# A change to a kernel

A Trainium2 kernel in raw Bass. Each change is traced through the code before it is run; then its result is given, and at the end why.

## The inputs

From the reference program:

~~~python
kernel_name = 'mk_xattn_seq_d4_seqx_r8_592f67'
~~~

The reference program's inputs, by name, type and shape:

~~~text
x: float32 [32, 64, 256]
ctx_2048: float32 [32, 64, 256]
mask_BxS2_ik0: int32 [32, 64]
mask_BxS2_bf1: bool [32, 64]
L0_xattn_ln1_scale: float32 [256]
L0_xattn_ln1_offset: float32 [256]
L0_xattn_wq1: float32 [256, 2048]
L0_xattn_bq1: float32 [2048]
L0_xattn_wk1: float32 [256, 2048]
L0_xattn_bk1: float32 [2048]
L0_xattn_wv1: float32 [256, 2048]
L0_xattn_bv1: float32 [2048]
L0_xattn_wo1: float32 [2048, 256]
L0_xattn_bo1: float32 [256]
L0_xattn_bias_k1: float32 [1, 1, 16, 128]
L0_xattn_bias_v1: float32 [1, 1, 16, 128]
L0_xattn_ln2_scale: float32 [256]
L0_xattn_ln2_offset: float32 [256]
L0_xattn_wq2: float32 [256, 2048]
L0_xattn_bq2: float32 [2048]
L0_xattn_wk2: float32 [256, 2048]
L0_xattn_bk2: float32 [2048]
L0_xattn_wv2: float32 [256, 2048]
L0_xattn_bv2: float32 [2048]
L0_xattn_wo2: float32 [2048, 256]
L0_xattn_bo2: float32 [256]
L0_xattn_bias_k2: float32 [1, 1, 16, 128]
L0_xattn_bias_v2: float32 [1, 1, 16, 128]
L0_xattn_ln_mlp_scale: float32 [256]
L0_xattn_ln_mlp_offset: float32 [256]
L0_xattn_w_fc1: float32 [256, 1024]
L0_xattn_b_fc1: float32 [1024]
L0_xattn_w_fc2: float32 [1024, 256]
L0_xattn_b_fc2: float32 [256]
L1_xattn_q_w: float32 [256, 256]
L1_xattn_q_b: float32 [256]
L1_xattn_kv_w: float32 [256, 512]
L1_xattn_kv_b: float32 [512]
L1_xattn_out_w: float32 [256, 256]
L1_xattn_out_b: float32 [256]
L1_xattn_postnorm_w: float32 [256]
L1_xattn_mlp_w1: float32 [256, 1024]
L1_xattn_mlp_b1: float32 [1024]
L1_xattn_mlp_w2: float32 [1024, 256]
L1_xattn_mlp_b2: float32 [256]
L2_xattn_ln1_w: float32 [256]
L2_xattn_ln1_b: float32 [256]
L2_xattn_q_w: float32 [256, 256]
L2_xattn_q_b: float32 [256]
L2_xattn_k_w: float32 [256, 256]
L2_xattn_k_b: float32 [256]
L2_xattn_v_w: float32 [256, 256]
L2_xattn_v_b: float32 [256]
L2_xattn_cproj_w: float32 [256, 256]
L2_xattn_cproj_b: float32 [256]
L2_xattn_ln2_w: float32 [256]
L2_xattn_ln2_b: float32 [256]
L2_xattn_fc_w: float32 [256, 1024]
L2_xattn_fc_b: float32 [1024]
L2_xattn_proj_w: float32 [1024, 256]
L2_xattn_proj_b: float32 [256]
L3_xattn_Wg: float32 [32, 64]
L3_xattn_bg: float32 [32]
L3_xattn_Wtheta: float32 [32, 64]
L3_xattn_btheta: float32 [32]
L3_xattn_Wphi: float32 [32, 64]
L3_xattn_bphi: float32 [32]
L3_xattn_Wz: float32 [64, 32]
L3_xattn_bz: float32 [64]
L3_xattn_gamma: float32 [64]
L3_xattn_beta: float32 [64]
~~~

## The kernel

This version passes the check below. Parts that the changes do not touch are left out, as marked.

~~~python
import math
from contextlib import ExitStack
import numpy as np
import concourse.bass as bass
from concourse import mybir
from concourse.alu_op_type import AluOpType as ALU
F32 = mybir.dt.float32
F32R = mybir.dt.float32r
I32 = mybir.dt.int32
U8 = mybir.dt.uint8
BF16 = mybir.dt.bfloat16
ACT = mybir.ActivationFunctionType
AX = mybir.AxisListType
P = 128
NB, SEQ, D = 32, 64, 256
TOK = NB * SEQ
TILES = TOK // P
KT = D // P
FF = 4 * D
FT = FF // P
CH = 512
NCH = TOK // CH
# ... lines 23 to 27 left out
NHP = H0 // 2
UPP = 2 * NCH
# ... lines 30 to 61 left out
def build(nc, wpack, ctxT, ctx_tok, x_in, mask1, mask2, cols_in, rows_in, vb_in, out, spill):
    ctx = ExitStack()
    with ctx:
        def sb(name, cols, dt=F32):
            return ctx.enter_context(nc.sbuf_tensor(name, [P, cols], dt))
        def semaphore(name):
            return ctx.enter_context(nc.semaphore(name))
        owned = {e: [] for e in ("pe", "act", "dve", "pool")}
        def stages(owner, ahead, names):
            got = []
            for name in names.split():
                s = Stage(semaphore(name), ahead)
# ... lines 74 to 77 left out
        def cut(t, k):
            return t.rearrange("p (k n) -> p k n", k=k)
# ... lines 80 to 91 left out
        split_arena = sb("split_arena", 4096, F32R)
# ... lines 93 to 96 left out
        ps = ctx.enter_context(nc.psum_tensor("ps", [P, 8, 512], F32))
# ... lines 98 to 107 left out
        def row(name):
            return rows[:, ROWS.index(name), :]
        ident = col("ident", 0, P)
        s_cols, s_rows, s_ctx, s_raw, s_vb, s_mask, s_spill, s_back, s_out = (
            semaphore("s_" + s) for s in "cols rows ctx raw vb mask spill back out".split())
        s_x = [semaphore(f"s_x{c}") for c in range(NCH)]
        def settled(e):
            e.sem_inc(s_turn, 1)
        s_turn = semaphore("s_turn")
        def split3(e, dst, lhs, rhs, start, stop):
            for n, (a, b) in enumerate(((0, 0), (0, 1), (1, 0))):
                last = e.matmul(dst, lhs[a], rhs[b], start=start and n == 0, stop=stop and n == 2,
                                skip_group_check=True)
# ... lines 121 to 146 left out
        def split_act(e, n, b, nth, pair):
# ... lines 148 to 151 left out
            for k in range(F_PIECES):
                a = slice(k * PACK // F_PIECES, (k + 1) * PACK // F_PIECES)
                e.activation(W[b][0][:, a], raw[:, a], ACT.Copy).then_inc(f_hi.sem, 1)
        (f_lo,) = (s.phase(NPACK * F_PIECES) for s in stages("", 0, "f_lo"))
        def piece_act(e, n, nth, k):
            a = slice(k * PACK // F_PIECES, (k + 1) * PACK // F_PIECES)
            e.wait_ge(s_raw, n * 16 + 16)
            e.activation(W[n % 2][0][:, a], raw[:, a], ACT.Copy).then_inc(f_hi.sem, 1)
        def piece_dve(e, n, nth, k):
            a = slice(k * PACK // F_PIECES, (k + 1) * PACK // F_PIECES)
            e.wait_ge(f_hi.sem, f_hi.at(nth * F_PIECES + k))
            e.tensor_tensor(W[n % 2][1][:, a], raw[:, a], W[n % 2][0][:, a].bitcast(F32), ALU.subtract).then_inc(f_lo.sem, 1)
            if k == F_PIECES - 1:
                e.wait_ge(f_lo.sem, piece(nth, k))
                e.wait_ge(w_lo.sem, w_lo.at(n - 1))
                e.sem_inc(w_lo.sem, 1)
        def piece(nth, k):
            return f_lo.at((nth - 4) * F_PIECES + k)
        def split_dve(e, n, b, nth, pair=False):
# ... lines 171 to 200 left out
        def context_act(e):
            e.wait_ge(s_ctx, 16)
            for k in range(KT):
                e.activation(cT[0][:, k, :], ctxraw[:, k, :], ACT.Copy).then_inc(c_hi.sem, 1)
# ... lines 205 to 220 left out
        class Parts:
            def __init__(self, pe, act, dve, pool):
                self.pe, self.act, self.dve, self.pool = pe, act, dve, pool
        class Norm:
# ... lines 225 to 234 left out
            def split(self, e, c, l=0):
                e.wait_ge(self.s["lo"].sem, self.s["lo"].at(l * (NCH * KT) + c * KT + (KT - 1)))
            def dve(self, e, c, l=0):
                self.dve_stats(e, c, l)
                self.dve_x(e, c, l)
# ... lines 240 to 283 left out
            def dve_lo(self, e, c, l=0):
                for k in range(KT):
                    e.wait_ge(self.s["hi"].sem, self.s["hi"].at((l * NCH + c) * KT + k))
                    e.tensor_tensor(hT[1][:, k, bass.ds(c * CH, CH)], tn[:, k, :],
                                                      hT[0][:, k, bass.ds(c * CH, CH)].bitcast(F32), ALU.subtract).then_inc(self.s["lo"].sem, 1)
            def pool(self, e, c, row=None, l=0):
                self.pool_pow(e, c, l)
                self.pool_row(e, c, row, l)
            def pool_pow(self, e, c, l=0):
                g = l * NCH + c
                if self.kind != "none":
                    e.wait_ge(self.s["var"].sem, self.s["var"].at(g))
                    e.tensor_tensor(r0, vare, minus_half, ALU.pow).then_inc(self.s["pow"].sem, 1)
            def pool_row(self, e, c, row, l=0):
                g = l * NCH + c
                if row is not None:
                    e.wait_ge(self.s["x"].sem, self.s["x"].at(g))
                    settled(e)
                    xs = x_sb[:, bass.ds(c * TPC, TPC), :]
                    e.tensor_tensor(xs, xs, each(row, TPC), ALU.add).then_inc(self.x_plus.sem, 1)
            def pe(self, e, c, banks, l=0):
                g = l * NCH + c
                e.wait_ge(self.s["x"].sem, self.s["x"].at(g))
                e.wait_ge(self.s["ev"].sem, self.s["ev"].at(g * KT - 1))
                for k in range(KT):
                    for j in range(TPC):
                        ins = e.transpose(ps[:, banks[k], j * P:(j + 1) * P], xn[:, j, k * P:(k + 1) * P], ident)
                    ins.then_inc(self.s["T"].sem, 1)
# ... lines 312 to 316 left out
            def act(self, e, c, banks, l=0):
                for part in range(2 * KT):
                    self.act_part(e, c, banks, part, l)
            def act_part(self, e, c, banks, part, l=0):
# ... lines 321 to 327 left out
                else:
                    e.wait_ge(s["ev"].sem, s["ev"].at(g * KT + k))
                    e.activation(hT[0][:, k, bass.ds(c * CH, CH)], tn[:, k, :], ACT.Copy).then_inc(s["hi"].sem, 1)
# ... lines 331 to 342 left out
        BQ, BK, BV, BS, BT, BO, BW = 0, 1, 2, (3, 4), 5, 6, 7
# ... lines 344 to 348 left out
        class Step:
# ... lines 350 to 356 left out
            def pack(self, w):
                n = self.l * NHP + w
                return w_lo.at(n if self.i is None else self.i * 2 + n)
        def pe_step(e, z):
            t = z.t
            if z.live(0):
# ... lines 363 to 365 left out
                e.wait_ge(A["kb"].sem, z.at(A["kb"], 0))
# ... lines 367 to 371 left out
                ins.then_inc(A["S"].sem, 1)
            if z.i is None and t in NORM_STEP:
                e.wait_ge(A["pt"].sem, z.at(A["pt"], -2))
                norm0.pe(e, NORM_STEP[t], NB0_HEAD, z.l)
            if z.live(1):
                u = t + 1
                w, c, hd = u // UPP, u % UPP // 2, u % 2
                if u % UPP == 0:
                    e.wait_ge(w_lo.sem, z.pack(w))
# ... lines 381 to 392 left out
            if z.live(-1):
                b = (t - 1) % 2
                e.wait_ge(A["nrm"].sem, z.at(A["nrm"], -1))
                e.wait_ge(A["pt"].sem, z.at(A["pt"], -2))
# ... lines 397 to 413 left out
            if z.live(-1):
                u = t - 1
                e.wait_ge(A["pt"].sem, z.at(A["pt"], -1))
# ... lines 417 to 438 left out
        def act_step(e, z):
# ... lines 440 to 447 left out
            if z.live(1):
                u = t + 1
                b = u % 2
                if u % UPP == 0:
                    e.wait_ge(w_lo.sem, z.pack(u // UPP))
                e.wait_ge(A["S"].sem, z.at(A["S"], -1))
# ... lines 454 to 456 left out
                e.activation(ks[b][:, :, 0:SEQ], cut(ps[:, BK, :], BPC), ACT.Identity, bias=head_col(u, 1)).then_inc(A["ke"].sem, 1)
            if z.live(-1):
# ... lines 459 to 463 left out
                e.activation(pts[u % 2][SEQ:P, :, SEQ:P], src[:, :, SEQ:P], ACT.Copy).then_inc(A["pt"].sem, 1)
# ... lines 465 to 470 left out
        def dve_step(e, z):
            t = z.t
            if z.live(1):
                u = t + 1
                if u % UPP == 0:
                    e.wait_ge(w_lo.sem, z.pack(u // UPP))
                e.wait_ge(A["S"].sem, z.at(A["S"], -1))
                e.tensor_copy(ks[u % 2][:, :, SEQ:KEYS0], each(head_col(u, 2), BPC)).then_inc(A["kb"].sem, 1)
# ... lines 479 to 481 left out
                e.wait_ge(A["S"].sem, z.at(A["S"], 0))
# ... lines 483 to 486 left out
            if z.live(-4):
# ... lines 488 to 493 left out
                e.tensor_tensor(xs, cut(ps[:, BW, :], 2), xs, ALU.add).then_inc(A["acc"].sem, 1)
# ... lines 495 to 514 left out
        def run_units(e, step, l, head, tail):
            lead, turn, drain = 5, 2 * UPP, 4
# ... lines 517 to 523 left out
            for t in range(lead + trips * turn, UNITS + drain):
# ... lines 525 to 561 left out
        def nothing(e, t=None):
# ... lines 563 to 585 left out
        def out_row(l):
            return rows[:, bass.ds(l, 1), :].rearrange("p a d -> p (a d)")
        def pool_attend(e):
# ... lines 589 to 593 left out
            e.tensor_tensor(xs, xs, each(row("bo1"), TPC), ALU.add).then_inc(norm0.x_plus.sem, 1)
# ... lines 595 to 609 left out
                chunk(e, NCH - 1, False, True)
            return run
        M = dict(zip("W1 W2".split(), stages("pe", 2, "m_W1 m_W2")))
        M |= zip("gel gh".split(), stages("act", 2, "m_gel m_gh"))
# ... lines 614 to 622 stand in the diff
            pack = (2 * NHP, 2 * NHP + 3, 2 * NHP + 6)[which]
            w1 = [w.rearrange("p (q k n) -> p q k n", k=KT, n=D) for w in W[pack % 2]]
            w2 = [cut(w, FT) for w in W[(pack + 1) % 2]]
            base = x_sb if residual is None else residual
            nth = None if seam is None else next(FAST)
            banks = (6, 7)
            def norm_work(engine, f, c, first):
# ... lines 630 to 641 left out
            def dve(e, c, first, last):
                if first and which == 0:
                    split_dve(e, pack + 1, (pack + 1) % 2, 3)
                for f in range(FT):
                    g = c * FT + f
# ... lines 647 to 652 stand in the diff
                        {"stats": n.dve_stats, "x": n.dve_x, "lo": n.dve_lo}[part](e, m, turn)
                    if last and seam is not None and f in (2, 4, 6):
                        piece_dve(e, seam, nth, f // 2 - 1)
                e.wait_ge(s["W2"].sem, s["W2"].at(c * FT + (FT - 1)))
                e.wait_ge(xr.sem, xr.at(c + x0))
                rt = base[:, bass.ds(c * TPC, TPC), :]
                e.tensor_tensor(x_sb[:, bass.ds(c * TPC, TPC), :],
                                              ps[:, 2:4, :].rearrange("p b (t d) -> p (b t) d", d=D), rt, ALU.add).then_inc(s["res"].sem, 1)
                if last and seam is not None:
                    piece_dve(e, seam, nth, F_PIECES - 1)
            @by_chunks
            def act(e, c, first, last):
                if first and which == 0:
                    split_act(e, pack + 1, (pack + 1) % 2, 3, False)
                for f in range(FT):
                    g = c * FT + f
                    e.wait_ge(s["W1"].sem, s["W1"].at(g))
                    e.wait_ge(s["gl"].sem, s["gl"].at(g - 2))
                    e.activation(gelu[:, f % 2, :], ps[:, f % 2, :], func, bias=col(f"fb{which}", f)).then_inc(s["gel"].sem, 1)
# ... lines 672 to 677 stand in the diff
                        e.wait_ge(s["W1"].sem, s["W1"].at((NCH - 1) * FT + f))
                        piece_act(e, seam, nth, f // 2)
            @by_chunks
            def pool(e, c, first, last):
                if first and which == 0:
                    for j in range(1, NCH):
                        norm.pool(e, j, row(out_row), l)
                if residual is not None:
                    rt = base[:, bass.ds(c * TPC, TPC), :]
                    settled(e)
                    e.tensor_tensor(rt, rt, each(row(out_row), TPC), ALU.add).then_inc(xr.sem, 1)
                if not (first and which == 0):
                    n, m = (norm, NCH - 1) if first else (nxt, c - 1)
                    if n is not None:
                        n.pool(e, m, n.row)
# ... lines 693 to 698 left out
            def start(e):
                norm.split(e, 0, l)
                e.wait_ge(w_lo.sem, w_lo.at(pack))
# ... lines 702 to 704 left out
            def pe(e, c, first, last):
                for f in range(FT):
                    if first and f == 0:
                        pass
                    elif f + 1 < FT:
                        up(e, c, f + 1)
                    elif not last:
                        norm.split(e, c + 1, l)
                        up(e, c + 1, 0)
                    if first and which == 0 and f == 0:
                        e.wait_ge(w_lo.sem, w_lo.at(pack + 1))
                    if first and which and f % 2 == 0:
                        e.wait_ge(f_lo.sem, piece(2 * which + 3, f // 2))
                    e.wait_ge(s["gl"].sem, s["gl"].at(c * FT + f))
                    if f == 0:
                        e.wait_ge(s["res"].sem, s["res"].at(c - 1))
                    for j in range(TPC):
                        ins = split3(e, ps[:, 2 + j // 2, j % 2 * D:(j % 2 + 1) * D],
# ... lines 723 to 728 stand in the diff
                        e.wait_ge(s["W1"].sem, s["W1"].at(NCH * FT - 1))
                        e.sem_inc(w_used.sem, 1)
                if last:
                    e.wait_ge(s["W2"].sem, s["W2"].at(NCH * FT - 1))
                    e.sem_inc(w_used.sem, 1)
            return s, start, Parts(pe, act, dve, pool)
        G = H1 // 2
# ... lines 736 to 741 stand in the diff
                self.at, self.number, self.emptied, self.ahead, self.bank = {}, {}, {}, {}, {}
                self.total = {self.ON_ACT: 0, self.ON_DVE: 0}
                self.newest = {}
# ... lines 745 to 754 stand in the diff
                        if use[0] != "norm":
                            self.number[use] = len(self.number) + 1
# ... lines 757 to 763 stand in the diff
            NU = NB // UB
            UH = HT // SEQ // UB
            NS = KT * UB
            NH = NB * SEQ // HT
            pack = 2 * NHP + 2 + 3 * (layer - 1)
# ... lines 769 to 777 stand in the diff
                arena, [2 * KT * 4 * P, G * P, 2 * G * P, 2 * 2 * 4 * D, NB // 4 * SEQ // 2, KT * HT, 2 * KT * 4 * nk] + [UB * KT * SEQ] * 2)
            raw_mask = t[:, 0:NB // 4 * SEQ].bitcast(I32) if own else arena[:, ARENA - P:].bitcast(U8)
            kv = [cut(a, KT) for a in carve(split_arena[:, 8 * D:], [KT * 4 * P] * 2)]
            qz = [cut(a, 8) for a in carve(qz, [KT * 4 * P] * 2)]
            qz = [a.rearrange("p (k u) (h n) -> p k u h n", k=KT, h=2) for a in qz]
            kT = [a.rearrange("p (k u n) -> p k u n", k=KT, u=4) for a in carve(kT, [KT * 4 * nk] * 2)]
            nv = 4 if own else 2
            v = [[cut(a, 4) for a in carve(b, [4 * D] * 2)] for b in carve(v, [2 * 4 * D] * 2)]
            t = [cut(a, G) for a in carve(t, [G * P] * 2)]
            pt = cut(pt, G)
            maskb = maskb.bitcast(BF16)
            pick = carve(small[:, 72:72 + 2 * PW], [PW] * 2)
# ... lines 790 to 793 left out
            asp = [[cut(split_arena[:, (2 * r + i) * D:(2 * r + i + 1) * D], KT) for i in range(2)] for r in range(2)]
            slots = Slots()
            slots.put(-1, ("q", 0), ("kc", 0), *([("kh", 0)] if own else []))
            slots.put(0, ("v", 0, 0), ("row",), *([("v", 0, 1)] if own else [("q", 1)]))
            for u in range(NU + 2):
# ... lines 799 to 801 left out
                if own:
                    if more and (u == 1 if nh == 1 else r == 0):
                        slots.put(u, ("q", nh), ("kc", nh))
                    if u % 2 == 1 and u >= 3:
                        slots.put(u, ("out", (u - 3) // 2))
                    if more and (u == 2 if nh == 1 else r == 1):
                        slots.put(u, ("kh", nh))
                    if more and r in (2, 3):
                        slots.put(u, ("v", nh, r - 2))
                    if u in (2, 3):
                        slots.put(u, ("norm", norm, NCH - 1, u - 2))
# ... lines 813 to 828 stand in the diff
            def out_of(use):
                if use[0] == "norm":
                    return use[1].s["ev"].sem, use[1].s["ev"].at(use[2] * KT + use[3])
                return (A_out if use[0] in slots.ON_ACT else V_out), slots.emptied[use]
            def bank_of(use):
                return ps[:, slots.bank[use], :]
            def weights(e, k):
                e.wait_ge(f_lo.sem, piece(nth_pack - 1, k))
# ... lines 837 to 843 stand in the diff
                    use[1].pe_half(e, use[2], slots.bank[use], use[3])
                    return
                h = use[1] if use[0] != "row" else None
                if use[0] in ("q", "kc", "kh"):
# ... lines 848 to 857 left out
                elif use[0] == "v":
                    if h == 0:
                        weights(e, 2)
                    if own:
                        e.wait_ge(kv_done, h + 1)
                    for m in range(2):
                        r = use[2] * 2 + m
                        i = h * nv + r
                        for k in range(KT):
                            if own:
                                lhs = [x[:, k, r * P:(r + 1) * P] for x in kv]
                            else:
                                lhs = [x[:, k, i * P:(i + 1) * P] for x in cT]
# ... lines 871 to 878 left out
                else:
                    e.wait_ge(lo_done, 2 * h + 2 if own else h + 1)
# ... lines 881 to 883 left out
                ins.then_inc(J_in, 1)
            def pe_scores(e, u):
                h, r = u // UH, u % UH
                if r == 0:
                    e.wait_ge(q_mask, h + 1)
                    e.wait_ge(*out_of(("kh" if own else "kc", h)))
                if u == 0:
                    e.wait_ge(mask_ready, layer)
                    e.wait_ge(before.sem, before.at(NCH - 1))
# ... lines 893 to 901 left out
                for k in range(KT):
                    for b in range(UB):
                        for j in range(G // KT):
                            at, rows_j = k * P + b * nk, slice(PW * j, PW * (j + 1))
                            ins = e.matmul(ps[:, j, at:at + nk],
                                           qz[h % 2][rows_j, k, r * UB + b, :, :].rearrange("p h n -> p (h n)"),
                                           kT[h % 2][rows_j, k, r * UB + b, :], start=False, stop=True, skip_group_check=True)
                ins.then_inc(S_done, 1)
            def pe_transpose(e, u):
                e.wait_ge(exp_done, u + 1)
# ... lines 912 to 963 stand in the diff
                if use[0] == "norm":
                    b = (slots.bank[use],) * KT
                    use[1].act_part(e, use[2], b, use[3])
                    use[1].act_part(e, use[2], b, KT + use[3])
                if use[0] not in slots.ON_ACT:
                    return
                h, bank = use[1], bank_of(use)
                e.wait_ge(J_in, number[use])
                if use[0] == "q":
                    if h:
                        e.wait_ge(q_mask, h)
                    for m in range(KT):
                        ins = e.activation(qp[:, m, :], bank[:, m * HT:(m + 1) * HT], ACT.Identity, bias=col(qb, m))
                elif use[0] == "v":
                    i = use[2]
                    if h >= 2:
                        e.wait_ge(P_done, (h - 1) * UH)
# ... lines 981 to 987 left out
                else:
                    if h >= 2:
                        e.wait_ge(S_done, (h - 1) * UH)
# ... lines 991 to 994 left out
                ins.then_inc(A_out, 1)
            def load_mask(e):
                for j in range(G // KT):
                    e.dma_start(raw_mask[PW * j:PW * j + 4, :], mask.rearrange("(i b) s -> i (b s)", i=4)).then_inc(s_mask, 16)
            def act(e):
                for use in uses_of[-1]:
                    act_use(e, use)
                e.activation(spare, col("one"), ACT.Exp)
                if own:
                    e.wait_ge(before.sem, before.at(NCH - 1))
                    e.dma_start(spill.rearrange("(t p) d -> p t d", p=P), x_sb).then_inc(s_spill, 16)
                for u in range(NU + 1):
                    if 1 <= u <= NU:
                        e.wait_ge(T_done, u)
                        if u > 1:
                            e.wait_ge(P_done, u - 1)
                        e.activation(pt, ps[:, BT[0]:BT[0] + 2, :].rearrange("p b (g n) -> p (b g) n", n=P), ACT.Copy).then_inc(p_copied, 1)
                    for use in uses_of[u][:1]:
                        act_use(e, use)
# ... lines 1014 to 1035 stand in the diff
                bank = bank_of(use)
                e.wait_ge(J_in, number[use])
                if use[0] == "row":
                    ins = e.tensor_tensor(brow, bank[:, 0:D], row(out_row), ALU.add)
                else:
                    p = use[1]
                    if p % 4 == 0:
                        e.wait_ge(x_bias, 1 + p // 4)
                    ins = e.tensor_tensor(x_sb[:, p, :], bank[:, 0:D], x_sb[:, p, :], ALU.add)
                ins.then_inc(V_out, 1)
            def dve_lo(e, w):
                p, part = (w // 2, slice(w % 2 * SEQ, (w % 2 + 1) * SEQ)) if own else (w, slice(0, P))
                e.wait_ge(hi_done, w + 1)
                e.tensor_tensor(asp[p % 2][1][:, :, part], cut(o[:, 0:KT * UB * SEQ], KT),
                                asp[p % 2][0][:, :, part].bitcast(F32), ALU.subtract).then_inc(lo_done, 1)
            def dve(e):
# ... lines 1052 to 1056 left out
                e.tensor_copy(bvs[0], col(vb, 0, KT)).then_inc(b_split, 1)
                e.wait_ge(b_split, 1)
                e.tensor_tensor(bvs[1], col(vb, 0, KT), bvs[0].bitcast(F32), ALU.subtract).then_inc(b_split, 1)
                e.wait_ge(sel_done, 1)
                e.tensor_copy(sel, sel32)
# ... lines 1062 to 1068 stand in the diff
                        cells = ps[:, 0:G // KT, 0:KT * P].rearrange("p j (g n) -> p j g n", n=nk)
                        e.wait_ge(S_done, u + 1)
                        if u:
                            e.wait_ge(sub_done, u)
                        e.tensor_reduce(mx[u % 2], cells, axis=AX.X, op=ALU.max).then_inc(max_done, 1)
                        e.wait_ge(max_done, u + 1)
                        if u >= 2:
                            e.wait_ge(T_done, u - 1)
# ... lines 1077 to 1087 stand in the diff
                        e.wait_ge(inv_done, w + 1)
                        if w:
                            e.wait_ge(lo_done, w)
                        e.tensor_tensor(o[:, 0:UB * KT * SEQ].rearrange("p (k b n) -> p b k n", b=UB, k=KT),
# ... lines 1092 to 1097 stand in the diff
                        norm.dve_x(e, NCH - 1)
                    if u == 4:
                        norm.dve_lo(e, NCH - 1)
                    step, first = (8, 9) if own else (4, 5)
                    for c in range(NCH - 1):
                        at = first + step * c
                        if u == at:
                            e.wait_ge(*out_of(("out", 4 * c + 3)))
                            nxt.dve_stats(e, c)
                        if u == at + 1:
                            nxt.dve_x(e, c)
                        if u == at + (7 if own else 3):
# ... lines 1110 to 1116 stand in the diff
                ins.then_inc(v_zero, 1)
                for h in range(NH):
                    if own:
                        if h:
                            e.wait_ge(*out_of(("v", h - 1, 1)))
# ... lines 1122 to 1128 left out
                        ins.then_inc(kv_done, 1)
                    e.wait_ge(*out_of(("q", h)))
                    if h == 0:
                        e.wait_ge(before.sem, before.at(NCH - 1))
                    if h >= 2:
                        e.wait_ge(S_done, (h - 1) * UH)
# ... lines 1135 to 1137 left out
                    ins.then_inc(q_mask, 1)
                    if h == 0:
                        norm.pool_pow(e, NCH - 1)
                        e.wait_ge(*out_of(("row",)))
                        if own:
                            e.wait_ge(s_spill, 16)
                    if h % 2 == 0:
                        c = h // 2
                        e.wait_ge(norm.s["x"].sem, norm.s["x"].at(c))
                        xs = x_sb[:, c * TPC:(c + 1) * TPC, :]
                        e.tensor_tensor(xs, xs, each(brow, TPC), ALU.add).then_inc(x_bias, 1)
# ... lines 1149 to 1165 stand in the diff
                                                 stages("dve", 4, "z_mx z_neg z_pe z_rec z_ge z_we z_st"))}
        Z |= {k: v.phase(TILES) for k, v in zip("xc nrm".split(), stages("pool", 4, "z_xc z_nrm"))}
        (z_c,) = (s.phase(16) for s in stages("", 0, "z_c"))
        (z_o,) = (s.phase(NCH) for s in stages("", 0, "z_o"))
# ... lines 1170 to 1172 left out
        s_ct = [semaphore(f"s_ct{b}") for b in range(2)]
# ... lines 1174 to 1190 left out
        def z_pe(e, z):
            t = z.t
            if z.live(-2):
                b = t % 2
                e.wait_ge(Z["nrm"].sem, z.at(Z["nrm"], -2))
                e.wait_ge(Z["pt"].sem, z.at(Z["pt"], -3))
# ... lines 1197 to 1216 left out
            if z.live(1):
# ... lines 1218 to 1220 left out
                e.wait_ge(s_ct[b], turns if z.i is None else z.i * (16 * NZ // 2) + turns)
# ... lines 1222 to 1229 left out
            if z.live(-2):
                e.wait_ge(Z["pt"].sem, z.at(Z["pt"], -2))
                e.wait_ge(Z["ye"].sem, z.at(Z["ye"], -3))
                for jh in range(2):
                    for a in range(2):
                        ins = e.matmul(ps[a * CI:(a + 1) * CI, 6, 0:D], gx[(t - 2) % 4][:, jh, a * CI:(a + 1) * CI],
                                       fT[:, (2 * a + jh) * D:(2 * a + jh + 1) * D], start=jh == 0, stop=jh == 1,
                                       skip_group_check=True)
                ins.then_inc(Z["Y"].sem, 1)
        def z_act(e, z):
            t = z.t
            if z.live(-2):
                e.wait_ge(Z["T"].sem, z.at(Z["T"], -2))
                e.wait_ge(Z["Y"].sem, z.at(Z["Y"], -3))
                e.activation(cut(fT, 2), ps[:, 4:6, :], ACT.Copy).then_inc(Z["pt"].sem, 1)
# ... lines 1245 to 1253 left out
            if z.live(-2):
                e.wait_ge(Z["Y"].sem, z.at(Z["Y"], -2))
                e.wait_ge(Z["wy"].sem, z.at(Z["wy"], -4))
                e.activation(yT[(t - 2) % 2][0:2 * CI, :], ps[0:2 * CI, 6, 0:D], ACT.Copy).then_inc(Z["ye"].sem, 1)
        def z_dve(e, z):
# ... lines 1259 to 1267 left out
            if z.live(1):
# ... lines 1269 to 1274 left out
                e.tensor_tensor(gx[(t + 1) % 4], cut(ps[:, 1, 0:4 * CI], 2), each(row("bg")[:, 0:2 * CI], 2), ALU.add).then_inc(Z["ge"].sem, 1)
# ... lines 1276 to 1297 left out
        def run_tiles(e, step):
            lead, drain = 4, 3
# ... lines 1300 to 1305 left out
            for t in range(lead + NZ * trips, TILES + drain):
                step(e, Tile(t, None))
        def sp_context(e):
            e.wait_ge(mlp2["res"].sem, mlp2["res"].at(NCH - 1))
# ... lines 1310 to 1315 left out
        def act_tiles(e):
            e.wait_ge(mlp2["res"].sem, mlp2["res"].at(NCH - 1))
# ... lines 1318 to 1322 left out
        def pool_tiles(e):
            e.wait_ge(mlp2["res"].sem, mlp2["res"].at(NCH - 1))
# ... lines 1325 to 1327 left out
        def dve_tiles(e):
            run_tiles(e, z_dve)
            lower = slice(0, SEQ)
            count = [0]
            def then(ins):
                ins.then_inc(z_c.sem, 1)
                e.wait_ge(z_c.sem, z_c.at(count[0]))
                count[0] += 1
            e.wait_ge(Z["st"].sem, Z["st"].at(TILES - 1))
# ... lines 1337 to 1374 left out
        def pe_program(e):
# ... lines 1376 to 1382 left out
            narrow2_part.pe(e)
            mlp2_part.pe(e)
            pe_tiles(e)
        def act_program(e):
            begin(e, "act")
            act_attend(e)
# ... lines 1389 to 1395 stand in the diff
            mlp2_part.act(e)
            act_tiles(e)
        def dve_program(e):
# ... lines 1399 to 1406 left out
        def pool_program(e):
# ... lines 1408 to 1411 left out
            e.wait_ge(s_back, 16)
# ... lines 1413 to 1422 left out
def kernel(**inputs):
# ... lines 1424 to 1450 left out
    vb = np.stack([np.concatenate(p) for p in pairs])
    consts = np.zeros((P, NCOL), np.float32)
    def put(name, *vectors):
        blocks = [a.reshape(-1, P).T if a.ndim == 1 else a for a in vectors]
        block = np.concatenate(blocks, axis=1)
        consts[:block.shape[0], COLS[name][0]:COLS[name][0] + block.shape[1]] = block
# ... lines 1457 to 1473 left out
    for name, w in (("bth", "btheta"), ("bph", "bphi"), ("bz", "bz"), ("gam", "gamma"), ("bet", "beta")):
        put(name, np.tile(v[f3 + w], 2)[:, None])
# ... lines 1476 to 1501 left out
    spill = nc.dram_tensor("spill", (TOK, D), F32, kind="Internal").ap()
# ... lines 1503 to 1505 left out
~~~

## The check

Each version is built for the chip and then run in the instruction-level simulator with its race detector on. The run must end, and the outputs must be finite and agree with the reference within bounds. A version can fail by a data race, a semaphore race, a deadlock, NaN or inf, wrong values, a read of memory that it has not written, or a refusal by the build. The simulator fills memory that was never written with NaN and refuses most reads of bytes that still belong to an earlier tile.

## Change 1, to the kernel above

~~~diff
--- before.py
+++ after.py
@@ -614,9 +614,9 @@
         M |= zip("gl res".split(), stages("dve", 2, "m_gl m_res"))
         gelu, resid = arena[:, 0:2 * CH], cut(arena[:, 2 * CH:2 * CH + TILES * D], TILES)
         gelu = cut(gelu, 2)
-        gsp = [[split_arena[:, (2 * b + i) * CH:(2 * b + i + 1) * CH] for i in range(2)] for b in range(2)]
+        gsp = [[split_arena[:, 4 * D + (2 * b + i) * CH:4 * D + (2 * b + i + 1) * CH] for i in range(2)] for b in range(2)]
         (r_plus,) = stages("pool", 2, "r_plus")
-        def mlp(which, func, norm, nxt, out_row, residual, seam):
+        def mlp(which, func, norm, nxt, out_row, residual, seam, front=None):
             s = {k: v.phase(NCH * (1 if k == "res" else FT)) for k, v in M.items()}
             xr, x0 = (r_plus.phase(NCH), 0) if residual is not None else (norm.x_plus, 2 * NCH if which == 0 else 0)
             l = 2 if which == 0 else 0
@@ -647,6 +647,8 @@
                     e.wait_ge(s["gh"].sem, s["gh"].at(g))
                     e.wait_ge(s["W2"].sem, s["W2"].at(g - 2))
                     e.tensor_tensor(gsp[f % 2][1], gelu[:, f % 2, :], gsp[f % 2][0].bitcast(F32), ALU.subtract).then_inc(s["gl"].sem, 1)
+                    if first and f == 0 and front is not None:
+                        front.last.dve(e)
                     for n, part, m, turn in norm_work("dve", f, c, first):
                         if part == "stats" and not first:
                             e.wait_ge(s["res"].sem, s["res"].at(m))
@@ -672,6 +674,8 @@
                     e.wait_ge(s["gel"].sem, s["gel"].at(g))
                     e.wait_ge(s["W2"].sem, s["W2"].at(g - 2))
                     e.activation(gsp[f % 2][0], gelu[:, f % 2, :], ACT.Copy).then_inc(s["gh"].sem, 1)
+                    if first and f == 0 and front is not None:
+                        front.last.act(e)
                     for n, part, m, turn in norm_work("act", f, c, first):
                         n.act_part(e, m, banks, part, turn)
                     if last and seam is not None and f % 2:
@@ -723,6 +727,8 @@
                                      [g[:, j * P:(j + 1) * P] for g in gsp[f % 2]],
                                      [w[:, f, :] for w in w2], f == 0 and j % 2 == 0, f == FT - 1)
                     ins.then_inc(s["W2"].sem, 1)
+                    if first and f == 0 and front is not None:
+                        front.last.pe(e)
                     for n, _, m, turn in norm_work("pe", f, c, first):
                         n.pe(e, m, banks, turn)
                     if last and f == FT - 2:
@@ -736,6 +742,8 @@
         PW = 2 * DH1
         HT = CH // 2
         mask_ready = semaphore("mask_ready")
+        class Next:
+            lead = after_act = last = None
         class Slots:
             ON_ACT, ON_DVE = ("q", "kc", "kh", "v"), ("out", "row")
             def __init__(self):
@@ -745,10 +753,10 @@
             def put(self, u, *uses):
                 for use in uses:
                     self.at.setdefault(u, []).append(use)
-            def count(self, first, last):
+            def count(self, first, pair, last):
                 for u in range(-1, last):
                     for i, use in enumerate(self.at.get(u, ())):
-                        self.bank[use] = first[i] if u < 0 else (7, 5)[i % 2]
+                        self.bank[use] = first[i] if u < 0 else pair[i % 2]
                         self.ahead[use] = self.newest.get(self.bank[use])
                         self.newest[self.bank[use]] = use
                         self.newest[u, self.bank[use]] = use
@@ -757,7 +765,7 @@
                             who = self.ON_ACT if use[0] in self.ON_ACT else self.ON_DVE
                             self.total[who] += 1
                             self.emptied[use] = self.total[who]
-        def narrow(layer, norm, nxt, qb, kb, vb, out_row, mask, before, drain):
+        def narrow(layer, norm, nxt, qb, kb, vb, out_row, mask, before, then):
             own = layer == 1
             nk = 2 * SEQ if own else SEQ
             UB = 1 if own else 2
@@ -769,9 +777,9 @@
             wb = W[pack % 2]
             nth_pack, nth_pool = next(FAST), next(POOLED)
             scale = 1.0 / (DH1 if own else math.sqrt(DH1))
-            BT, BP = (4, 5), 6
-            S_done, T_done, P_done, P_half, J_in, A_out, q_mask, V_out, kv_done = (
-                semaphore(f"h{layer}_{n}") for n in "scores probsT values half filled act_out qmask dve_out keysvalues".split())
+            BT, BP, BJ = (4, 5), (6,) if own else (5, 6), (7, 5) if own else (7, 4)
+            S_done, T_done, P_done, J_in, A_out, q_mask, V_out, kv_done = (
+                semaphore(f"h{layer}_{n}") for n in "scores probsT values filled act_out qmask dve_out keysvalues".split())
             max_done, sub_done, exp_done, p_copied, inv_done, mul_done, hi_done, lo_done, x_bias, sel_done, b_split, v_zero = (
                 semaphore(f"h{layer}_{n}") for n in "max sub exp copied inv mul hi lo xbias sel bsplit vzero".split())
             qz, pt, t, v, maskb, qp, kT, o, inv = carve(
@@ -813,16 +821,16 @@
                     if u >= 14 and u % 8 in (6, 7):
                         slots.put(u, ("norm", nxt, (u - 14) // 8, u % 8 - 6))
                 else:
-                    if u >= 2:
-                        slots.put(u, ("out", u - 2))
                     if more and u:
                         slots.put(u, *([("q", nh)] if r == 0 else []), *([("kc", nh)] if r == 0 or nh == 1 else []),
                                   *([("v", nh, 0)] if r == 1 else []))
+                    if u >= 2:
+                        slots.put(u, ("out", u - 2))
                     if u in (2, 3):
                         slots.put(u, ("norm", norm, NCH - 1, u - 2))
                     if u >= 7 and u % 4 == 3 and (u - 7) // 4 < NCH - 1:
                         slots.put(u, *(("norm", nxt, (u - 7) // 4, k) for k in range(KT)))
-            slots.count((7, 5, 4), NU + 2)
+            slots.count((7, 5, 4) if own else (7, 4), BJ, NU + 2)
             number = slots.number
             n_uses = len(number)
             uses_of = {u: slots.at.get(u, ()) for u in range(-1, NU + 2)}
@@ -837,7 +845,7 @@
             def pe_use(e, u, use):
                 if slots.ahead[use] is not None:
                     e.wait_ge(*out_of(slots.ahead[use]))
-                if slots.bank[use] == BT[1] and 1 <= u <= NU:
+                if slots.bank[use] == BJ[1] and 1 <= u <= NU:
                     e.wait_ge(p_copied, u)
                 bank = bank_of(use)
                 if use[0] == "norm":
@@ -912,52 +920,54 @@
                 if u:
                     e.wait_ge(p_copied, u)
                 for half in range(2):
-                    use = slots.newest.get((u if u else 0, BT[half])) or (slots.newest.get((-1, BT[half])) if u == 0 else None)
+                    use = slots.newest.get((u, BT[half])) or (slots.newest.get((-1, BT[half])) if u == 0 else None)
                     if use is not None:
                         e.wait_ge(*out_of(use))
+                    if BT[half] == BP[0] and u:
+                        e.wait_ge(mul_done, u)
                     for n in range(4):
                         ins = e.transpose(ps[:, BT[half], n * P:(n + 1) * P], t[u % 2][:, 4 * half + n, :], ident)
                 ins.then_inc(T_done, 1)
-            def pe_values(e, u, b):
+            def pe_values(e, u):
                 h, r = u // UH, u % UH
-                if b == 0:
-                    e.wait_ge(p_copied, u + 1)
-                    if u:
-                        e.wait_ge(mul_done, u)
-                    e.wait_ge(*out_of(("v", h, r // 2 if own else 0)))
-                else:
-                    e.wait_ge(P_half, u + 1)
+                e.wait_ge(p_copied, u + 1)
+                if u:
+                    e.wait_ge(mul_done, u)
+                e.wait_ge(*out_of(("v", h, r // 2 if own else 0)))
                 for what in range(2):
                     for k in range(KT):
                         for half in range(2):
-                            for j in range(G // KT):
-                                rows_b = slice(b * nk, (b + 1) * nk)
-                                at = (b * 2 + what) * KT * SEQ + k * SEQ
-                                lhs = (v[h % 2][half][rows_b, r, k * P + j * PW:k * P + (j + 1) * PW] if what == 0
-                                       else pick[half][rows_b, :])
-                                ins = e.matmul(ps[j * PW:(j + 1) * PW, BP, at:at + SEQ], lhs,
-                                               pt[rows_b, j * KT + k, half * SEQ:(half + 1) * SEQ],
-                                               start=half == 0, stop=half == 1, skip_group_check=True)
-                ins.then_inc(P_done if b == UB - 1 else P_half, 1)
+                            for b in range(UB):
+                                for j in range(G // KT):
+                                    rows_b = slice(b * nk, (b + 1) * nk)
+                                    at = what * KT * SEQ + k * SEQ
+                                    lhs = (v[h % 2][half][rows_b, r, k * P + j * PW:k * P + (j + 1) * PW] if what == 0
+                                           else pick[half][rows_b, :])
+                                    ins = e.matmul(ps[j * PW:(j + 1) * PW, BP[b], at:at + SEQ], lhs,
+                                                   pt[rows_b, j * KT + k, half * SEQ:(half + 1) * SEQ],
+                                                   start=half == 0, stop=half == 1, skip_group_check=True)
+                ins.then_inc(P_done, 1)
             def pe(e):
                 e.wait_ge(norm.s["ev"].sem, norm.s["ev"].at((NCH - 1) * KT - 1))
                 for use in uses_of[-1]:
                     pe_use(e, -1, use)
-                for u in range(NU + 2):
+                for u in range(NU + 1):
                     if u < NU:
                         pe_scores(e, u)
                     if 1 <= u <= NU:
                         pe_transpose(e, u - 1)
                     if u == NU:
                         e.wait_ge(sub_done, NU)
-                        drain(e)
-                    behind = list(range(UB)) if 1 <= u <= NU else []
+                        then.lead(e)
                     for i, use in enumerate(uses_of[u]):
-                        if i and behind:
-                            pe_values(e, u - 1, behind.pop(0))
+                        if i == 1 and u:
+                            pe_values(e, u - 1)
                         pe_use(e, u, use)
-                    for b in behind:
-                        pe_values(e, u - 1, b)
+                    if len(uses_of[u]) < 2 and u:
+                        pe_values(e, u - 1)
+            def pe_last(e):
+                for use in uses_of[NU + 1]:
+                    pe_use(e, NU + 1, use)
                 e.wait_ge(J_in, n_uses)
                 e.sem_inc(w_used.sem, 1)
             def act_use(e, use):
@@ -1014,22 +1024,26 @@
                     if u < NU:
                         e.wait_ge(sub_done, u + 1)
                         e.activation(t[u % 2], t[u % 2], ACT.Exp, scale=scale).then_inc(exp_done, 1)
-                    for use in uses_of[u][1:UB]:
+                    for use in uses_of[u][1:] if not own else ():
                         act_use(e, use)
-                    if 1 <= u <= NU:
-                        w = u - 1
-                        p, part = (w // 2, slice(w % 2 * SEQ, (w % 2 + 1) * SEQ)) if own else (w, slice(0, P))
-                        e.wait_ge(mul_done, w + 1)
-                        if p >= 2 and part.start == 0:
-                            e.wait_ge(J_in, number["out", p - 2])
-                        e.activation(asp[p % 2][0][:, :, part], cut(o[:, 0:KT * UB * SEQ], KT), ACT.Copy).then_inc(hi_done, 1)
-                    for use in uses_of[u][UB:]:
+                    if 1 <= u < NU:
+                        act_hi(e, u - 1)
+                    for use in uses_of[u][1:] if own else ():
                         act_use(e, use)
                     if NU - 2 <= u:
                         e.wait_ge(J_in, number["v", NH - 1, nv // 2 - 1])
                         piece_act(e, pack + 2, nth_pack, u - (NU - 2))
+            def act_hi(e, w):
+                p, part = (w // 2, slice(w % 2 * SEQ, (w % 2 + 1) * SEQ)) if own else (w, slice(0, P))
+                e.wait_ge(mul_done, w + 1)
+                if p >= 2 and part.start == 0:
+                    e.wait_ge(J_in, number["out", p - 2])
+                e.activation(asp[p % 2][0][:, :, part], cut(o[:, 0:KT * UB * SEQ], KT), ACT.Copy).then_inc(hi_done, 1)
+            def act_last(e):
+                act_hi(e, NU - 1)
                 e.wait_ge(J_in, n_uses)
                 piece_act(e, pack + 2, nth_pack, F_PIECES - 1)
+                then.after_act(e)
             def dve_use(e, use):
                 if use[0] not in slots.ON_DVE:
                     return
@@ -1062,7 +1076,7 @@
                 e.wait_ge(s_mask, 16 * 4 * layer)
                 e.tensor_scalar(maskb, raw_mask, 0.0, NEG, ALU.is_equal, ALU.mult).then_inc(mask_ready, 1)
                 e.wait_ge(mask_ready, layer)
-                for u in range(NU + 2):
+                for u in range(NU + 1):
                     if u >= 2:
                         dve_lo(e, u - 2)
                     if u < NU:
@@ -1077,11 +1091,11 @@
                         m4 = mx[u % 2].rearrange("p j (g a) -> p j g a", a=1).to_broadcast([P, G // KT, NS, nk])
                         e.tensor_tensor(t[u % 2].rearrange("p (j k) (b n) -> p j (k b) n", k=KT, n=nk), cells, m4,
                                         ALU.subtract).then_inc(sub_done, 1)
-                    for use in uses_of[u]:
+                    for use in uses_of[u] if own else ():
                         dve_use(e, use)
                     if 1 <= u <= NU:
                         w = u - 1
-                        both = ps[:, BP, 0:UB * 2 * KT * SEQ].rearrange("p (b s k n) -> p b s k n", b=UB, s=2, k=KT)
+                        both = ps[:, BP[0]:BP[0] + UB, 0:2 * KT * SEQ].rearrange("p b (s k n) -> p b s k n", s=2, k=KT)
                         e.wait_ge(P_done, w + 1)
                         e.reciprocal(inv[:, 0:UB * KT * SEQ].rearrange("p (b k n) -> p b (k n)", b=UB, k=KT),
                                      both[:, :, 1, :, :].rearrange("p b k n -> p b (k n)")).then_inc(inv_done, 1)
@@ -1092,6 +1106,8 @@
                                         both[:, :, 0, :, :],
                                         inv[:, 0:UB * KT * SEQ].rearrange("p (b k n) -> p b k n", b=UB, k=KT),
                                         ALU.mult).then_inc(mul_done, 1)
+                    for use in uses_of[u] if not own else ():
+                        dve_use(e, use)
                     if u == 0:
                         norm.dve_stats(e, NCH - 1)
                     if u == 1:
@@ -1110,7 +1126,12 @@
                             nxt.dve_lo(e, c)
                     if NU - 1 <= u:
                         piece_dve(e, pack + 2, nth_pack, u - (NU - 1))
-                piece_dve(e, pack + 2, nth_pack, 3)
+            def dve_last(e):
+                dve_lo(e, NU - 1)
+                for use in uses_of[NU + 1]:
+                    dve_use(e, use)
+                for k in (2, 3):
+                    piece_dve(e, pack + 2, nth_pack, k)
             def pool(e):
                 for a in v[0] + v[1]:
                     ins = e.memset(a.rearrange("p m n -> p (m n)"), 0.0)
@@ -1149,17 +1170,26 @@
                     if h == 1:
                         split_pool(e, pack + 1, (pack + 1) % 2, nth_pool, False)
                     if h >= 3 and h % 2 == 1:
-                        nxt.pool(e, (h - 3) // 2, nxt.row)
+                        nxt.pool_pow(e, (h - 3) // 2)
+                    if h >= 4 and h % 2 == 0:
+                        nxt.pool_row(e, h // 2 - 2, nxt.row)
+                nxt.pool_row(e, NCH - 2, nxt.row)
+            then.last = Parts(pe_last, act_last, dve_last, None)
             return load_mask, Parts(pe, act, dve, pool)
+        next1, next2 = Next(), Next()
         norm1 = Norm("none", 0.0, static_affine("one"))
         mlp0, mlp0_start, mlp0_part = mlp(0, ACT.Gelu, norm0, norm1, "b_fc2", None, 2 * NHP + 2)
         rms1 = Norm("rms", 1e-6, static_affine("rms"))
-        load_mask1, narrow1_part = narrow(1, norm1, rms1, "l1q", "l1k", "l1v", "out_b", mask1, mlp0["res"], lambda e: mlp1_start(e))
+        load_mask1, narrow1_part = narrow(1, norm1, rms1, "l1q", "l1k", "l1v", "out_b", mask1, mlp0["res"], next1)
         norm2 = Norm("layer", 1e-5, static_affine("l2n"))
-        mlp1, mlp1_start, mlp1_part = mlp(1, ACT.Gelu_apprx_tanh, rms1, norm2, "mlp_b2", resid, 2 * NHP + 5)
+        mlp1, mlp1_start, mlp1_part = mlp(1, ACT.Gelu_apprx_tanh, rms1, norm2, "mlp_b2", resid, 2 * NHP + 5, next1)
         norm2m = Norm("layer", 1e-5, static_affine("l2m"), row=row("proj_b"))
-        load_mask2, narrow2_part = narrow(2, norm2, norm2m, "l2q", "l2k", "l2v", "cproj_b", mask2, mlp1["res"], lambda e: mlp2_start(e))
-        mlp2, mlp2_start, mlp2_part = mlp(2, ACT.Gelu_apprx_tanh, norm2m, None, None, None, None)
+        load_mask2, narrow2_part = narrow(2, norm2, norm2m, "l2q", "l2k", "l2v", "cproj_b", mask2, mlp1["res"], next2)
+        mlp2, mlp2_start, mlp2_part = mlp(2, ACT.Gelu_apprx_tanh, norm2m, None, None, None, None, next2)
+        def fetch_residual(e):
+            e.dma_start(resid, spill.rearrange("(t p) d -> p t d", p=P)).then_inc(s_back, 16)
+        next1.lead, next1.after_act = mlp1_start, fetch_residual
+        next2.lead, next2.after_act = mlp2_start, nothing
         Z = {k: v.phase(TILES) for k, v in zip("F pj T Y wy".split(), stages("pe", 4, "z_F z_pj z_T z_Y z_wy"))}
         Z |= {k: v.phase(TILES) for k, v in zip("exp pt ye".split(), stages("act", 4, "z_exp z_pt z_ye"))}
         Z |= {k: v.phase(TILES) for k, v in zip("mx neg pe rec ge we st".split(),
@@ -1389,7 +1419,6 @@
             mlp0_part.act(e)
             load_mask1(e)
             narrow1_part.act(e)
-            e.dma_start(resid, spill.rearrange("(t p) d -> p t d", p=P)).then_inc(s_back, 16)
             mlp1_part.act(e)
             load_mask2(e)
             narrow2_part.act(e)
~~~

### Trace

1. The diff, hunk by hunk.
- `gsp` moves by 4*D = 1024 columns inside `split_arena`; `mlp` gains `front`.
- The mlp's dve, act and pe parts call `front.last` at f == 0 of the first chunk, before `norm_work`.
- `Next` holder; `count` takes a bank pair.
- `narrow` takes `then`; `BP` becomes (6,) or (5, 6), `BJ` (7, 5) or (7, 4); `P_half` goes.
- Layer 2 puts "out" after q/kc/v; first banks are (7, 4).
- `pe_use` tests `BJ[1]`; `pe_transpose` waits `mul_done` when a transpose bank is also a values bank.
- `pe_values` does both b at once, into banks BP[b].
- Loops end at NU; the rest goes to `pe_last`, `act_last` and `dve_last`.
- Layer 2 DVE uses run after the mul; `both` spans UB banks.
- Pool splits `nxt.pool` into `pool_pow` and a later `pool_row`.
- The residual DMA moves into `after_act`.

2. Sizes. D = 256, CH = 512, KT = 2, TOK = 2048, TILES = 16, NCH = 4, HT = 256, NH = 8. Two halves of four transposes each give G = 8, PW = 32. Layer 1: UB = 1, NU = 32, UH = 4. Layer 2: UB = 2, NU = 16, UH = 2.

3. Last pieces: is any lost or doubled? ACT now does `act_hi(e, u - 1)` for u = 1..NU-1, so w = 0..NU-2, and `act_last` does NU-1. DVE `dve_lo` covers w = 0..NU-2 for u = 2..NU, then NU-1. ACT makes weight pieces 0, 1, 2 in the loop and 3 in `act_last`; DVE makes 0, 1 at u = NU-1, NU and then 2, 3. `uses_of[NU+1]` holds only out 15 in both layers. All counts match.

4. Does the interleave with the mlp deadlock? PE at u = NU runs `then.lead`, giving W1(0). ACT then does gelu(0) and gh(0), DVE gl(0), and PE's W2 at f = 0 needs piece 0, which DVE made at u = NU-1. Then ACT's `act_hi(NU-1)` waits `mul_done` NU, which DVE reached at u = NU; `dve_lo` follows, PE's out 15 follows `lo_done`, and ACT's `wait_ge(J_in, n_uses)` is met. Of these waits, the one in `dve_last` for f_hi of piece 3 comes last. No cycle.

5. Arena overlap at that point. `gelu` is arena 0..1024, inside `qz` (0..2048). The last scores precede W1(0) on PE, whose matmuls complete in order, as the Trainium skill's TensorE page states; ACT waits W1 first. `resid` is 1024..5120, over qz, pt (2048..3072) and t (3072..5120). Its DMA is issued after ACT's wait on `n_uses`, past the last values and transposes. This holds.

6. Layer 2 PSUM. Transposes use banks 4, 5, values 5, 6, uses 7, 4, scores 0..3. Transposes of unit u wait `p_copied` u, `newest` (u, 4) and `mul_done` u, so DVE has left bank 5. Values wait `p_copied` u+1 and `mul_done` u. Uses on bank 4 wait `p_copied`. At u = 7 the list is v(7), out(4), norm(7), norm(4); norm waits out's DVE evacuation, which follows P_done, and the values are issued before i = 1. No loop of waits.

7. Accumulation flags there. For each (what, k), half 0 starts and half 1 stops; b picks the bank and j the 32-partition quadrant. Between start and stop of one bank × quadrant no other matmul writes it, so the `has_written` rule of the Trainium skill's PSUM page is kept. Row tiles 0..63 and 64..127 now write different banks, so they do not access one bank at the same time, which that page rules out.

8. Operand shapes: `ps[:, BP[0]:BP[0] + UB, 0:256]` regrouped as p b s k n gives [P, UB, 2, 2, 64]; one PSUM tensor per DVE instruction. Legal as printed.

9. Pool. Layer 2 pow at h = 3, 5, 7, row at h = 4, 6 and after. At h = 4 the row waits x of chunk 0, made by DVE at u = 6; scores(6) need `q_mask` 4, given at h = 3. At h = 6 x of chunk 1 comes at u = 10, needing `q_mask` 6, given at h = 5. No cycle.

10. Now `split_arena`. `asp` is 0..1024. `kv` is `carve(split_arena[:, 8 * D:], [KT * 4 * P] * 2)`, 2048..3072 and 3072..4096. Old `gsp` was 0..2048, disjoint from `kv`. New `gsp[0]` is 1024..2048 and `gsp[1]` 2048..3072: exactly `kv[0]`. The move clears asp, yet it lands on the layer 1 keys/values.

11. Can mlp1's `gsp[1]` meet kv's last read? ACT's `piece_act` from u = NU-2 waits J_in of the last "v" use, so kv is dead by then. Closed on that side.

12. Can kv's first write meet mlp0's `gsp[1]`? mlp0 writes `gsp[1]` at every odd f of chunks 0..3, and PE reads it until the last W2. Pool writes kv in layer 1's loop: `if own: if h: e.wait_ge(*out_of(("v", h - 1, 1)))`, which waits nothing at h = 0, then `then_inc(kv_done, 1)`. Only after that come `wait_ge(*out_of(("q", h)))` and `if h == 0: e.wait_ge(before.sem, before.at(NCH - 1))`, with `before` = mlp0["res"]. So the printed wait for mlp0's end stands behind the kv writes.

13. Does pool arrive there while mlp0 runs? In mlp0, `residual` is None; norm1 is kind "none", for which `pool_pow` does nothing, and it is built with no row argument, so its `pool_row` appears to do nothing. After norm0's chunks pool has nothing left to wait for. Next are the `v` memsets at arena 5120..9216, clear of gelu, with no wait. Then kv at h = 0. Its source lines (1122 to 1128) are left out; a wait for norm1's split of chunk 0 would be met during mlp0's chunk 1, since `norm_work` handles chunk c-1 in chunk c. Chunks 1..3 still write and read `gsp[1]`. Nothing printed orders pool's kv[0] writes with them.

14. Weighing. Banks, counts and deferred tails close. The riskiest access is pool's first write of `kv[0]` at 2048..3072 against mlp0's ACT/DVE writes and PE reads of `gsp[1]`; the only printed wait on mlp0's end follows it. Hidden lines could hold an earlier wait, which leaves room for a pass. The forecast is a data race in `split_arena`.

Verdict before the run: it fails with a data race (chance of passing: 36 in 100).

### Result

The version failed with a data race.

~~~text
RaceCondition: Single-core race (core 0)
WRITE(split_arena) without proper synchronization with prior op READ(split_arena) which is PE instruction #7044, but this WRITE is only synchronized with PE instructions through #7024.
Prior Instruction I-9338 :  PE Matmult out=[dt.float32@ps_set+1024:[[4096, 128], [1, 256]]] in=[dt.float32r@W11_set+1792:[[2048, 128], [1, 256]], dt.float32r@split_arena_set+2048:[[4096, 128], [1, 128]]] start_tensor_calc=False stop_tensor_calc=False tile_size=(128, 128) tile_position=(0, 0) 
Current Instruction I-6102 :  PL TensorCopy wait:S[n_lo]>=28 out=[dt.float32r@split_arena_set+2048:[[4096, 128], [128, 8], [1, 64]]] in=[dt.float32@ch0_set:[[8192, 128], [2048, 2], [1, 256]]] 
~~~

## Trying a fix

Steps 12 and 13 found it: Pool's TensorCopy into `kv[0]` (column 2048, wait `n_lo` >= 28) covers PE through #7024, not mlp0's `gsp[1]` read #7044. Old columns for `which == 0` part them without delaying Pool; the later mlps keep clear of `asp`.

~~~diff
--- before.py
+++ after.py
@@ -615,7 +615,8 @@
         gelu, resid = arena[:, 0:2 * CH], cut(arena[:, 2 * CH:2 * CH + TILES * D], TILES)
         gelu = cut(gelu, 2)
-        gsp = [[split_arena[:, 4 * D + (2 * b + i) * CH:4 * D + (2 * b + i + 1) * CH] for i in range(2)] for b in range(2)]
         (r_plus,) = stages("pool", 2, "r_plus")
         def mlp(which, func, norm, nxt, out_row, residual, seam, front=None):
+            g0 = 0 if which == 0 else 4 * D
+            gsp = [[split_arena[:, g0 + (2 * b + i) * CH:g0 + (2 * b + i + 1) * CH] for i in range(2)] for b in range(2)]
             s = {k: v.phase(NCH * (1 if k == "res" else FT)) for k, v in M.items()}
             xr, x0 = (r_plus.phase(NCH), 0) if residual is not None else (norm.x_plus, 2 * NCH if which == 0 else 0)
~~~

mlp0 now fills columns 0 to 2048, and `kv` starts at 2048, so Pool's early copy meets no read of it. mlp1 and mlp2 stay at 1024 to 3072, off `asp`; layer 1's `kv` is dead there. No count or space total changes. The risks are a left-out use of `gsp` outside `mlp`, and a second fault in the deferred tails or the layer 2 banks. The traced waits close, so a pass is more likely. Chance of passing: 77 in 100.

The patched version passed the check.

The pass confirms that `kv[0]` no longer meets mlp0's reads, and that no use of `gsp` outside `mlp` was missed. The patched version was not run on a chip. The patch cures the fault: it separates columns and adds no wait. Only mlp0, which has no `front`, goes back to its old columns, so the deferred tails and their overlap stay. No other printed place needs the same mending.

## Why change 1 failed

Two buffers on the same partitions of an SBUF arena, used by different engines, at least one of them writing, need either disjoint columns or an order between their accesses, made by a semaphore wait or a chain of waits. The change moved mlp0's `gsp[1]` onto `kv[0]` and gave neither. Before the change mlp0's `gsp` ended at 2048, where `kv` begins, so Pool's early copy was safe without waiting for mlp0's end. A chip could compute wrong values: the Trainium skill's overview says engines synchronize only through semaphores, and any odd f that runs after the copy would write over `kv[0]`.

The trace in hindsight. The trace reached the real cause. Steps 10, 12 and 13 decided it.

Step 13 rested on left-out lines for the source of the copy and for `norm_work`'s order. The message shows the copy reading `ch0`, with a wait on `n_lo`, and says that the write is synchronized with PE only through #7024. So no left-out earlier wait covers the read #7044, and the doubt in step 14 is settled. The trace named no second fault. The patched version keeps the deferred tails, banks and pool split of steps 3 to 9, and its pass agrees with them in the simulator.

To carry over. When a scratch buffer is moved inside a shared arena to clear one neighbour, list every other carve of that arena by column range. For each overlap in which at least one side writes, look for what orders the later buffer's accesses after the earlier buffer's last reads and writes, be it one wait or a chain of waits. Do this for both the phase before and the phase after.
